# A change to a kernel

A Trainium2 kernel in raw Bass. Each change is traced through the code before it is run; then its result is given, and at the end why.

## The inputs

The reference program's inputs, by name, type and shape:

~~~text
x: float32 [8, 256, 256]
ctx_1024: float32 [8, 120, 256]
L0_attn_Wq: float32 [256, 1024]
L0_attn_Wk: float32 [256, 1024]
L0_attn_Wv: float32 [256, 1024]
L0_attn_Wo: float32 [1024, 256]
L0_attn_bo: float32 [256]
L0_xattn_Wq: float32 [256, 256]
L0_xattn_Wk: float32 [256, 256]
L0_xattn_Wv: float32 [256, 256]
L0_xattn_gru_wih: float32 [768, 256]
L0_xattn_gru_whh: float32 [768, 256]
L0_xattn_gru_bih: float32 [768]
L0_xattn_gru_bhh: float32 [768]
L0_xattn_slot_norm_w: float32 [256]
L0_xattn_input_norm_w: float32 [256]
L0_ffn_gate_w: float32 [256, 8]
L0_ffn_gate_b: float32 [8]
L0_ffn_sh_w1: float32 [256, 1024]
L0_ffn_sh_b1: float32 [1024]
L0_ffn_sh_w2: float32 [1024, 256]
L0_ffn_sh_b2: float32 [256]
L0_ffn_ew1: float32 [8, 256, 1024]
L0_ffn_eb1: float32 [8, 1024]
L0_ffn_ew2: float32 [8, 1024, 256]
L0_ffn_eb2: float32 [8, 256]
~~~

## The kernel

This version passes the check below. Parts that the changes do not touch are left out, as marked.

~~~python
import itertools
from contextlib import ExitStack
import concourse.bass as bass
from concourse import mybir
F32 = mybir.dt.float32
F16 = mybir.dt.float16
BF16 = mybir.dt.bfloat16
U32 = mybir.dt.uint32
I32 = mybir.dt.int32
ALU = mybir.AluOpType
ACT = mybir.ActivationFunctionType
AX = mybir.AxisListType.X
P = 128
WS = 64.0
# ... lines 15 to 20 left out
HILO = ((0, 0), (0, 1), (1, 0))
def split_matmuls(pe, out, pairs, first=True, last=True, **kw):
    products = [(w[i], x[j]) for w, x in pairs for i, j in HILO]
    for n, (w, x) in enumerate(products):
        mm = pe.matmul(out, w, x, start=first and n == 0, stop=last and n == len(products) - 1, **kw)
    return mm
def decoder_layer(nc, a, out):
    PE, SC, VE, PO, SY = nc.tensor, nc.scalar, nc.vector, nc.gpsimd, nc.sync
    NB, S, D = a["x"].shape
    M = a["ctx_1024"].shape[1]
    INNER = a["L0_attn_Wq"].shape[1]
    HD = 64
    E, _, I = a["L0_ffn_ew1"].shape
    T = NB * S
    NT, DC, IC = T // P, D // P, I // P
    PAIRS = INNER // P
    ITEMS = NB * PAIRS
    DOUBLES = PAIRS // 2
    STAGES = NB * DOUBLES
    G3 = 3 * D
    GT = 512
    NG = T // GT
    BG = GT // S
    ITERS = 3
    STEPS = ITERS * NG
    TG = GT // P
    NTILE = 2 * T // P + E - 1
    SCALE = float(HD) ** -0.5
    XSCALE = float(D) ** -0.5
    top = ExitStack()
    with top:
        def sb(ctx, name, shape, dt=F32):
            return ctx.enter_context(nc.sbuf_tensor(name, shape, dt))
        def sem(name):
            return top.enter_context(nc.semaphore(name))
        STAGED = 3
        ps = top.enter_context(nc.psum_tensor("ps", [P, 8, 512], F32))
        ident = sb(top, "ident", [P, P])
        ones = sb(top, "ones", [P, P])
        one_f16 = sb(top, "one_f16", [P, 1], F16)
# ... lines 61 to 66 left out
        xT = sb(top, "xT", [P, NG, 2, DC, GT], F16)
        slots = sb(top, "slots", [P, NG, DC, GT])
        sw = sb(top, "sw", [P, 8 * I], F16)
        xg = sb(top, "xg", [P, 2, D + 2])
        gw = sb(top, "gw", [P, DC, E])
        gwh = [sb(top, f"gw_{i}", [P, DC, E], F16) for i in range(2)]
# ... lines 73 to 84 left out
        def batch_xT(i, b):
            return xT[:, b * S // GT, i, :, b * S % GT:b * S % GT + S]
        def part(t, at, n, dt=F32):
            v = t if t.dtype == dt else t.bitcast(dt)
            size = 2 if dt == F16 else 4
            return v[:, at // size:at // size + n]
        sw_flat = sw[:, :]
        slots_flat = slots[:, :, :, :].rearrange("p g c t -> p (g c t)")
# ... lines 93 to 97 left out
        halves = nc.dram_tensor("halves", [PIECES, P, 2 * I], F16, kind="Internal").ap()
# ... lines 99 to 122 left out
        wn = [part(sw_flat, 6 * I * i, 6 * D).rearrange("p (g n) -> p g n", n=D) for i in range(2)]
        wk, wq = (part(sw_flat, 12 * I + 2 * I * i, DC * D).rearrange("p (c n) -> p c n", c=DC) for i in range(2))
        wv = part(slots_flat, 4 * NB * D, DC * D).rearrange("p (c n) -> p c n", c=DC)
        ctxt = part(slots_flat, 0, NB * D).rearrange("p (b n) -> p b n", b=NB)
        xw_in = sem("xw_in")
        NLOAD = 10
        def context_loads():
# ... lines 130 to 141 left out
            for n, (dst, src) in enumerate(loads):
                SY.dma_start(dst, src, allow_slow_non_contiguous=n >= 6).then_inc(xw_in, 16)
        held = ExitStack()
        whh = [sb(held, f"whh{i}", [P, DC, G3], F16) for i in range(2)]
        kq = [sb(held, f"kq{i}", [P, DC, NB * M], F16) for i in range(2)]
        b_tz = sb(held, "b_tz", [P, 6])
        snw = sb(held, "snw", [P, DC])
        ssc = sb(held, "ssc", [P, NB])
        rc = sb(held, "rc", [P, NB])
        wst = [sb(held, f"wst{i}", [P, DC * INNER]) for i in range(4)]
        wqkv = [sb(held, f"wqkv{i}", [P, DC, 3, INNER], F16) for i in range(2)]
        wihT = part(wst[0], 0, DC * G3).rearrange("p (c n) -> p c n", c=DC)
        sqc = part(wst[1], 0, D)
        wb = part(wst[2], 0, DC * G3).rearrange("p (c n) -> p c n", c=DC)
        wa = part(wst[2], 4 * DC * G3, DC * D).rearrange("p (c n) -> p c n", c=DC)
        pnT = part(wst[3], 0, DC * NB * M).rearrange("p (c n) -> p c n", c=DC)
        wbh = [part(wst[0], 2 * DC * G3 * i, DC * G3, F16).rearrange("p (c n) -> p c n", c=DC) for i in range(2)]
        pnh = [part(wst[1], 2 * DC * NB * M * i, DC * NB * M, F16).rearrange("p (c n) -> p c n", c=DC) for i in range(2)]
        vw = [w[:, :, :, :].rearrange("p c k n -> p (c k n)").rearrange("p (b n) -> p b n", b=NB) for w in wqkv]
# ... lines 161 to 163 left out
        half = NB * M // 2
        TURNS, CONTEXTS, FOLDS, KEYS = 6, 10, 14, 18
        SHARES_MADE = KEYS + 2 * (NG - 1)
        VW_SHARES = 2 * NB
        def prep_tensor(n):
# ... lines 169 to 180 left out
            elif n < CONTEXTS:
                ch, k = (n - TURNS) // 2, (n - TURNS) % 2
                if n == TURNS:
                    PE.wait_ge(c_scaled, NB)
                for at in range(NB // 2):
                    mm = PE.transpose(bank[:, at * M:at * M + M], ctxt[0:M, k * NB // 2 + at, ch * P:ch * P + P],
# ... lines 187 to 210 left out
        def prep_scalar(n, bank):
            SC.wait_ge(xw_mm, n + 1)
            SC.copy(slots[:, (n - KEYS) // 2, (n - KEYS) % 2, :], ps[:, bank, :]).then_inc(h_out, 1)
        def prep_vector(n):
            bank = ps[:, 6, :]
            VE.wait_ge(xw_mm, n + 1)
            if n < TURNS:
# ... lines 218 to 225 left out
                else:
                    VE.tensor_scalar(cols(whh[0]), src, WS, None, ALU.mult).then_inc(xw_hi, 1)
                    VE.wait_ge(xw_hi, s + 1)
                    VE.scalar_tensor_tensor(cols(whh[1]), src, WS, cols(whh[0]), ALU.mult,
                                            ALU.subtract).then_inc(xw_out, 1)
# ... lines 231 to 241 left out
            else:
                d, k = (n - FOLDS) // 2, (n - FOLDS) % 2
                m = slice(k * half, (k + 1) * half)
                VE.tensor_scalar(kq[0][:, d, m], bank[:, 0:half], snw[:, d:d + 1], None, ALU.mult).then_inc(xw_hi, 1)
                VE.wait_ge(xw_hi, 5 + n - FOLDS + 1)
                VE.scalar_tensor_tensor(kq[1][:, d, m], bank[:, 0:half], snw[:, d:d + 1], kq[0][:, d, m], ALU.mult,
                                        ALU.subtract).then_inc(xw_out, 1)
        def context_biases():
# ... lines 250 to 254 left out
            VE.tensor_scalar(snw[:, :], nw[:, 1, :], XSCALE * WS, None, ALU.mult).then_inc(bias_done, 1)
            VE.wait_ge(bias_done, 4)
        def context_squares(b):
            if b == 0:
                SC.wait_ge(xw_in, 16 * NLOAD)
                SC.wait_ge(w_lo, 10)
            else:
                SC.wait_ge(c_sq, b)
            SC.activation(sqc[0:M, :], ctxt[0:M, b, :], ACT.Square, accum_out=ssc[0:M, b:b + 1]).then_inc(c_sq, 1)
        def context_mean():
            VE.wait_ge(c_sq, NB)
            VE.tensor_scalar(ssc[0:M, :], ssc[0:M, :], 1.0 / D, RMS_EPS, ALU.mult, ALU.add).then_inc(c_eps, 1)
        def context_root():
            PO.wait_ge(c_eps, 1)
            PO.tensor_tensor(rc[0:M, :], ssc[0:M, :], powh[0:M, 0:NB], ALU.pow).then_inc(c_made, 1)
        def context_scale(b):
            VE.wait_ge(c_made, 1)
            VE.tensor_scalar(ctxt[0:M, b, :], ctxt[0:M, b, :], rc[0:M, b:b + 1], None, ALU.mult).then_inc(c_scaled, 1)
        FOLDED = [(wb, wbh, r, slice(0, G3), WS) for r in range(DC)] + [
            (pnT, pnh, r, slice(k * half, (k + 1) * half), 1.0) for k in range(2) for r in range(DC)]
        FOLDED_AT = {26: (0,), 27: (1,), 28: (2,), 29: (3, 4), 30: (5,)}
        def folded_high(q):
            src, parts, r, cols, scale = FOLDED[q]
            if q == 0:
                PO.wait_ge(xw_out, FOLDS)
            PO.tensor_scalar(parts[0][:, r, cols], src[:, r, cols], scale, None, ALU.mult).then_inc(c_made, 1)
        def folded_low(q):
            src, parts, r, cols, scale = FOLDED[q]
            VE.wait_ge(c_made, 1 + q + 1)
            VE.scalar_tensor_tensor(parts[1][:, r, cols], src[:, r, cols], scale, parts[0][:, r, cols], ALU.mult,
                                    ALU.subtract).then_inc(xw_out, 1)
        def vw_bank(i):
            return (6, 0, 2, 3, 1, 2, 3, 1, 0)[i] if i <= 2 * 4 else i % 4
        def vw_tensor(i):
            b, k = i // 2, i % 2
            before = [q for q in range(i) if vw_bank(q) == vw_bank(i)]
            if before:
                PE.wait_ge(vw_lo, before[-1] + 1)
            elif i == 0:
# ... lines 294 to 300 stand in the diff
                PE.wait_ge(o_hi, STAGES)
                PE.wait_ge(o_lo, STAGES)
            rows, cols = slice(b * M, (b + 1) * M), slice(k * 3 * P, (k + 1) * 3 * P)
            mm = split_matmuls(PE, ps[0:M, vw_bank(i), 0:3 * P], [
                ([pnh[h][:, r, rows] for h in range(2)], [wbh[h][:, r, cols] for h in range(2)]) for r in range(DC)])
            mm.then_inc(vw_mm, 1)
        def vw_part(i, h):
            return vw[h][0:M, i // 2, i % 2 * 3 * P:(i % 2 + 1) * 3 * P]
        def vw_high(i):
            SC.wait_ge(vw_mm, i + 1)
            SC.copy(vw_part(i, 0), ps[0:M, vw_bank(i), 0:3 * P]).then_inc(vw_hi, 1)
        def vw_low(i):
            VE.wait_ge(vw_hi, i + 1)
            VE.tensor_tensor(vw_part(i, 1), ps[0:M, vw_bank(i), 0:3 * P], vw_part(i, 0), ALU.subtract).then_inc(vw_lo, 1)
        sh = [[part(wst[2 + g], 2 * DC * GT * i, DC * GT, F16).rearrange("p (c n) -> p c n", c=DC) for i in range(2)]
              for g in range(2)]
        sq = part(wst[2], 4 * DC * GT, DC * GT).rearrange("p (c n) -> p c n", c=DC)
        sqs = part(wst[3], 4 * DC * GT, GT)
# ... lines 319 to 332 left out
        def high_part(n):
# ... lines 334 to 339 left out
            SC.copy(sh[n % NG][0][:, :, :], slots[:, n % NG, :, :]).then_inc(h_hi, 1)
# ... lines 341 to 373 left out
        def low_part(n):
# ... lines 375 to 377 left out
            VE.tensor_tensor(sh[n % NG][1][:, :, :], slots[:, n % NG, :, :], sh[n % NG][0][:, :, :],
                             ALU.subtract).then_inc(h_lo, 1)
# ... lines 380 to 382 left out
                VE.wait_ge(r_pow, n)
            VE.tensor_scalar(msq[:, :], ps[:, 6, 0:TG], 1.0 / (D if n < WHOLE else D * SQ_UP), RMS_EPS, ALU.mult,
                             ALU.add).then_inc(r_msq, 1)
        def slot_root(n):
            PO.wait_ge(r_msq, meaned(n))
            if n >= 1:
                PO.wait_ge(rb_mm, n)
            PO.tensor_tensor(rms[:, :], msq[:, :], powh[:, 0:TG], ALU.pow).then_inc(r_pow, 1)
        p_out = [sem(f"p_out{u}") for u in range(STAGED)]
        with ExitStack() as c:
# ... lines 393 to 399 stand in the diff
            oT = [sb(c, f"oT{i}", [P, PAIRS, S], F16) for i in range(2)]
            nmx, den, rden = ([sb(c, f"{k}{u}", [P, 4, 2]) for u in range(2)] for k in ("nmx", "den", "rden"))
            bst = sb(c, "bst", [P, 2, 6])
            mv = sb(c, "mv", [P, 2, 2])
            ve = sb(c, "ve", [P, 2])
            rstd = sb(c, "rstd", [P, 2])
            warm = sb(c, "warm", [P, 1])
            piece = [sb(c, f"piece{u}", [P, I]) for u in range(STAGED)]
            parted = [sb(c, f"parted{u}", [P, 2 * I], F16) for u in range(STAGED)]
            bo_in = sem("bo_in")
            p_in = [sem(f"p_in{u}") for u in range(STAGED)]
            p_hi, p_lo = sem("p_hi"), sem("p_lo")
            w_in = [sem(f"w_in{i}") for i in range(4)]
            x_in = [sem(f"x_in{i}") for i in range(3)]
            w_rest, w_hi, w_lo, bo_added = sem("w_rest"), sem("w_hi"), sem("w_lo"), sem("bo_added")
# ... lines 415 to 421 stand in the diff
            nc.all_engine_barrier()
            FIRST, LAST = -2, STAGES
            X_EARLY = 2
            SHARES = PAIRS // 2
            WQ, WK, WV, WO = range(4)
            FIRST_COLS = INNER // 2
            CUTS = ((WQ, 0), (WK, 0), (WV, 0), (WQ, 1), (WK, 1), (WV, 1), (WO, 0), (WO, 1), (WO, 2), (WO, 3))
            HIGH_AT = {-2: (3,), -1: (4, 5), 0: (6,), 1: (7,), 2: (8,), 3: (9,)}
            LOW_AT = {-1: (3, 4), 0: (5, 6), 1: (7,), 2: (8,), 3: (9,)}
            def weight_part(t, n, h):
# ... lines 432 to 434 left out
            def query_tile(t):
                return slice(0, P) if t == 0 else slice(P, 3 * P)
            def batch_ending(j):
                return j // DOUBLES - 1 if j >= DOUBLES and j % DOUBLES == 0 else None
            def batch_turned(j):
                return j // DOUBLES + X_EARLY if j % DOUBLES == 1 and j // DOUBLES + X_EARLY < NB else None
# ... lines 441 to 452 left out
            for j in range(LOW_FROM, STAGES):
                for place, n in enumerate(room(j)):
# ... lines 455 to 476 left out
            def piece_high(q):
# ... lines 478 to 480 left out
                SC.mul(piece_part(q, 0), like_part(q), WS).then_inc(p_hi, 1)
            def piece_low(n):
# ... lines 483 to 489 left out
                VE.scalar_tensor_tensor(share(piece_part(q, 1)), share(like_part(q)), WS, share(piece_part(q, 0)), ALU.mult,
                                        ALU.subtract).then_inc(p_lo, 1)
# ... lines 492 to 533 left out
            def attention_pool():
                def normalise(m, p):
                    u = m % 2
                    PO.wait_ge(recip, 2 * m + p + 1)
                    for h in (2 * p, 2 * p + 1):
                        for t in range(2):
                            r = query_tile(t)
# ... lines 541 to 546 left out
                    PO.tensor_tensor(rows, rows, bo[:, :].unsqueeze(1).broadcast_to((P, 2, D)),
                                     ALU.add).then_inc(bo_added, 1)
                def root(b):
                    PO.wait_ge(y_stat, 5 * (b + 1))
                    PO.tensor_tensor(rstd[:, :], ve[:, :], powh[:, 0:2], ALU.pow).then_inc(y_rstd, 1)
                for j in range(FIRST, LAST + 1):
                    if j >= 0 and j % DOUBLES == 0 and j // DOUBLES < NB:
                        add_bias(j // DOUBLES)
                    if 0 <= j + 1 < STAGES:
                        normalise(j + 1, 0)
                        normalise(j + 1, 1)
                    if batch_ending(j) is not None and j < LAST:
                        root(batch_ending(j))
                    if j == 8:
                        context_root()
                    for q in FOLDED_AT.get(j, ()):
                        folded_high(q)
                square_sums(0)
                root(NB - 1)
                slot_root(0)
                PO.wait_ge(zeroed, 32)
            def attention_tensor():
                def turn_inputs(b):
                    PE.wait_ge(x_in[min(b, 2)], 16)
                    bank = input_bank(b)
                    shares = (b - X_EARLY) * DOUBLES + 1 - SHARES_FROM + 1
                    if shares > 0:
                        PE.wait_ge(xw_out, shares)
                    for ch in range(DC):
                        for t in range(S // P):
                            tr = PE.transpose(ps[:, bank, ch * S + t * P:ch * S + t * P + P],
                                              xs[:, 2 * b + t, ch * P:ch * P + P], ident[:, :])
                    tr.then_inc(x_turned, 1)
                def turn_prob(m):
                    for p in range(2):
                        if m + 1 < STAGES:
                            PE.wait_ge(masked, 8 * (m + 1) + 4 * (p + 1))
                        PE.wait_ge(normed, 8 * m + 4 * (p + 1))
                        for h in (2 * p, 2 * p + 1):
                            for blk in range(3):
                                mm = PE.transpose(ps[:, 2 + h, blk * P:blk * P + P],
                                                  prob[m % 2][:, h, blk * P:blk * P + P], ident[:, :])
                        mm.then_inc(p_turned, 1)
# ... lines 590 to 596 stand in the diff
                    for k in range(2):
                        if n == 0:
                            PE.wait_ge(w_lo, k + 1)
                        if n == PAIRS // 2:
                            PE.wait_ge(w_lo, k + 4)
                        w = [[wqkv[h][:, ch, k, cols] for h in range(2)] for ch in range(DC)]
                        x = [[batch_xT(h, b)[:, ch, :] for h in range(2)] for ch in range(DC)]
                        mm = split_matmuls(PE, ps[:, 0, k * S:(k + 1) * S], list(zip(w, x)))
                    mm.then_inc(qk_mm, 1)
                def scores(m):
# ... lines 607 to 618 stand in the diff
                    PE.wait_ge(v_out, min(m + 2, STAGES))
                    for p in range(2):
                        for t, key, at in ((0, 0, 0), (1, 0, P), (1, 1, 2 * P)):
                            for h in range(2):
                                r = slice(HD * h, HD * h + HD)
                                mm = PE.matmul(ps[r, 1, (2 * p + t) * P:(2 * p + t) * P + P], v_sb[m % 2][:, key, p, r],
                                               pT[:, 2 * p + h, at:at + P], start=key == 0, stop=key == t,
                                               skip_group_check=True)
                    mm.then_inc(o_mm, 1)
                def project_v(m):
                    b, at = m // DOUBLES, m % DOUBLES * 2 * P
# ... lines 630 to 634 left out
                    elif m == 1:
                        PE.wait_ge(v_out, 1)
                    if m == DOUBLES // 2:
                        PE.wait_ge(w_lo, 6)
                    for t in range(S // P):
# ... lines 640 to 663 left out
                for j in range(FIRST, LAST + 1):
                    if 0 <= j + 1 < STAGES:
                        scores(j + 1)
                    if 0 <= j - 1 < STAGES:
                        if j == LAST:
# ... lines 669 to 671 left out
                    if j + 2 < STAGES:
                        project_qk(2 * (j + 2))
                    if share_at(j) is not None:
                        turned = min(X_EARLY + (j + 2) // DOUBLES, NB)
# ... lines 676 to 678 left out
                    if j == LAST:
                        vw_tensor(2)
                        vw_tensor(3)
                    if 0 <= j < STAGES:
                        turn_prob(j)
                    if 0 <= j - 1 < STAGES:
                        output_projection(j - 1)
                    if j + 2 < STAGES:
                        project_qk(2 * (j + 2) + 1)
                    if batch_turned(j) is not None:
# ... lines 689 to 691 left out
                    if 0 <= j + 1 < STAGES:
# ... lines 693 to 696 left out
            def attention_scalar():
                def inputs_high(b):
                    SC.wait_ge(x_turned, b + 1)
                    bank = input_bank(b)
                    SC.copy(batch_xT(0, b),
                            ps[:, bank, :].rearrange("p (c t) -> p c t", c=DC)).then_inc(x_hi, 1)
                def weight_high(i):
# ... lines 704 to 710 left out
                    SC.mul(weight_part(hi, n, h), weight_part(src, n, h), WS).then_inc(w_hi, 1)
                def exponentials(m, p):
                    u = m % 2
                    for h in (2 * p, 2 * p + 1):
                        SC.wait_ge(masked, 8 * m + 2 * (h + 1))
                        for t in range(2):
                            at = prob[u][:, h, query_tile(t)]
                            SC.activation(at, at, ACT.Exp, bias=nmx[u][:, h, t:t + 1], scale=-1.0,
                                          accum_out=den[u][:, h, t:t + 1]).then_inc(exped, 1)
                def queries_keys(n):
# ... lines 721 to 732 stand in the diff
                        SC.wait_ge(o_mm, m - 1)
                    SC.mul(v_sb[m % 2][:, :, :, :], ps[:, 1, :].rearrange("p (t m n) -> p t m n", t=2, m=2),
                           1 / WS).then_inc(v_out, 1)
                def heads_high(m):
                    slot, b = 2 * (m % DOUBLES), m // DOUBLES
                    SC.wait_ge(o_mm, m + 1)
                    if b >= 1:
                        SC.wait_ge(y_mm, (b - 1) * SHARES + slot // 2 + 1)
                    SC.copy(oT[0][:, slot:slot + 2, :].rearrange("p s q -> p (s q)"), ps[:, 1, :]).then_inc(o_hi, 1)
                inputs_high(0)
                weight_high(0)
                weight_high(1)
                inputs_high(1)
                weight_high(2)
                for j in range(FIRST, LAST + 1):
                    if 0 <= j < STAGES:
                        values_out(j)
                    if 0 <= j + 1 < STAGES:
                        exponentials(j + 1, 0)
                    if j == LAST:
                        vw_high(0)
# ... lines 754 to 777 stand in the diff
                    if batch_turned(j) is not None:
                        inputs_high(batch_turned(j))
                squared_slots(0)
                high_part(1)
                vw_high(2)
                vw_high(3)
                squared_slots(1)
                vw_high(4)
            def attention_vector():
                def inputs_low(b):
                    VE.wait_ge(x_hi, b + 1)
                    bank = input_bank(b)
                    VE.tensor_tensor(batch_xT(1, b),
                                     ps[:, bank, :].rearrange("p (c t) -> p c t", c=DC),
                                     batch_xT(0, b), ALU.subtract).then_inc(x_lo, 1)
                def weight_low(i):
                    n, h = CUTS[i]
                    VE.wait_ge(w_hi, i + 1)
                    hi, lo = ((w[:, :, n, :] for w in wqkv) if n < 3 else (w[:, :, :] for w in wo))
                    src = wst[n][:, :].rearrange("p (c n) -> p c n", c=DC if n < 3 else PAIRS)
                    VE.scalar_tensor_tensor(weight_part(lo, n, h), weight_part(src, n, h), WS, weight_part(hi, n, h),
                                            ALU.mult, ALU.subtract).then_inc(w_lo, 1)
                def masks(m, p):
                    u = m % 2
                    VE.wait_ge(s_mm, 2 * m + p + 1)
                    if p == 0 and m >= 2:
                        VE.wait_ge(p_turned, 2 * (m - 1))
                    for h in (2 * p, 2 * p + 1):
                        for t in range(2):
# ... lines 807 to 812 stand in the diff
                    VE.reciprocal(rden[u][:, h, :], den[u][:, h, :]).then_inc(recip, 1)
                def probs_turned(m):
# ... lines 815 to 821 stand in the diff
                    VE.wait_ge(o_hi, m + 1)
                    VE.tensor_tensor(lo, ps[:, 1, :], hi, ALU.subtract).then_inc(o_lo, 1)
                def add_projection(b):
                    rows = xs[:, 2 * b:2 * b + 2, :]
                    VE.wait_ge(bo_added, b + 1)
                    VE.wait_ge(y_mm, SHARES * (b + 1))
                    VE.scalar_tensor_tensor(rows, ps[:, 7, :].rearrange("p (t n) -> p t n", n=D), 1 / WS, rows, ALU.mult,
                                            ALU.add).then_inc(y_added, 1)
                    VE.wait_ge(y_added, b + 1)
                    for t in range(2):
                        VE.bn_stats(bst[:, t, :], xs[:, 2 * b + t, :]).then_inc(y_stat, 1)
                    VE.wait_ge(y_stat, 5 * b + 2)
                    if b >= 1:
                        VE.wait_ge(y_out, 2 * b)
                    for t in range(2):
                        VE.bn_aggr(mv[:, t, :], bst[:, t, :]).then_inc(y_stat, 1)
                    VE.wait_ge(y_stat, 5 * b + 4)
                    VE.tensor_scalar(ve[:, :].unsqueeze(2), mv[:, :, 1:2], LN_EPS, None,
                                     ALU.add).then_inc(y_stat, 1)
                def first_norm(b):
                    VE.wait_ge(y_rstd, b + 1)
                    for t in range(2):
                        row = xs[:, 2 * b + t, :]
                        VE.tensor_scalar(row, row, mv[:, t, 0:1], rstd[:, t:t + 1], ALU.subtract,
# ... lines 846 to 852 left out
                for j in range(FIRST, LAST + 1):
                    if 0 <= j + 1 < STAGES:
                        masks(j + 1, 0)
                        masks(j + 1, 1)
                    if j == LAST:
                        vw_low(0)
                        vw_low(1)
                    for n in low_shares.get((j, 0), ()):
                        piece_low(n)
                    if 0 <= j + 1 < STAGES:
# ... lines 863 to 868 stand in the diff
                        reciprocals(j + 1, 1)
                    if batch_ending(j - 1) is not None and j - 1 < LAST:
                        first_norm(batch_ending(j - 1))
                    share = share_at(j)
                    if share is not None and share < KEYS:
# ... lines 874 to 883 stand in the diff
                        context_biases()
                    if j == 8:
                        context_mean()
                    if 9 <= j < 9 + NB // 2:
                        context_scale(2 * (j - 9))
# ... lines 889 to 896 stand in the diff
                vw_low(3)
                mean_square(0)
                first_norm(NB - 1)
            attention_sync()
            attention_loads()
            constants_pool()
            attention_scalar()
            constants_vector()
            attention_vector()
            attention_tensor()
# ... lines 907 to 952 left out
        def norm_scale(g):
            VE.wait_ge(n_rstd, g + 1)
            for t in range(TG):
                row = xs[:, g * TG + t, :]
                VE.tensor_scalar(row, row, mv2[g % 2][:, t, 0:1], rs2[g % 2][:, t:t + 1], ALU.subtract,
# ... lines 958 to 965 left out
        def norm_high(g):
            SC.wait_ge(n_forth, g + 1)
            SC.copy(xT[:, g, 0, :, :], ps[:, norm_pair(g):norm_pair(g) + 2, :]).then_inc(n_hi, 1)
        def norm_low(g):
            VE.wait_ge(n_hi, g + 1)
            VE.tensor_tensor(xT[:, g, 1, :, :], ps[:, norm_pair(g):norm_pair(g) + 2, :], xT[:, g, 0, :, :],
                             ALU.subtract).then_inc(n_lo, 1)
        def gate_cuts():
            VE.wait_ge(gate_in, 32)
            VE.tensor_scalar(gwh[0][:, :, :], gw[:, :, :], WS, None, ALU.mult).then_inc(gate_cut, 1)
            VE.wait_ge(gate_cut, 1)
            VE.scalar_tensor_tensor(gwh[1][:, :, :], gw[:, :, :], WS, gwh[0][:, :, :], ALU.mult,
                                    ALU.subtract).then_inc(gate_cut, 1)
# ... lines 979 to 987 left out
        def norm_logits(g):
            VE.wait_ge(gate_mm, g + 1)
            VE.scalar_tensor_tensor(lg[:, g * TG:(g + 1) * TG, :],
                                    ps[:, norm_pair(g), 0:TG * E].rearrange("p (t e) -> p t e", e=E), 1 / WS,
# ... lines 992 to 1017 left out
        with ExitStack() as c:
            sh.extend([sb(c, f"s{i}{g}", [P, DC, GT], F16) for i in range(2)] for g in range(2, NG))
            sqh = [sb(c, f"sqs{i}", [P, GT], F16) for i in range(2)]
            rr = sb(c, "rr", [P, GT])
            sc = sb(c, "sc", [P, BG, S])
            ex = sb(c, "ex", [P, BG, S])
            an = sb(c, "an", [P, GT])
            anh = [[sb(c, f"an{i}{u}", [P, GT], F16) for i in range(2)] for u in range(2)]
# ... lines 1026 to 1032 left out
            tr_, tz, hn, t1, t2, nn, dl = (sb(c, k, [P, GT]) for k in ("tr_", "tz", "hn", "t1", "t2", "nn", "dl"))
# ... lines 1034 to 1046 left out
            def slots_tensor():
# ... lines 1048 to 1052 left out
                def context_scores(n):
# ... lines 1054 to 1058 left out
                    for k in range(BG):
                        m = slice((g * BG + k) * M, (g * BG + k + 1) * M)
                        w = [[kq[h][:, ch, m] for h in range(2)] for ch in range(DC)]
                        x = [[sh[g][h][:, ch, k * S:(k + 1) * S] for h in range(2)] for ch in range(DC)]
                        mm = split_matmuls(PE, ps[0:M, 5, k * S:(k + 1) * S], list(zip(w, x)))
                    mm.then_inc(sc_mm, 1)
                def column_sums(n):
# ... lines 1066 to 1070 left out
                    for t in range(TG):
                        k = t * P // S
# ... lines 1073 to 1085 left out
                def from_update(n, bank, chunk, alone):
                    g, u = n % NG, n % 2
                    for k in range(BG):
                        w = [vw[i][0:M, g * BG + k, chunk * P:chunk * P + P] for i in range(2)]
                        x = [anh[u][i][0:M, k * S:(k + 1) * S] for i in range(2)]
                        mm = split_matmuls(PE, ps[:, bank, k * S:(k + 1) * S], [(w, x)], first=alone and k == 0,
# ... lines 1092 to 1173 left out
            def slots_scalar():
                def sums_high(n):
# ... lines 1176 to 1178 left out
                    SC.mul(sqh[0][:, :], sqs[:, :], SQ_UP).then_inc(h_sq, 1)
                def rms_out(n):
# ... lines 1181 to 1183 left out
                    SC.copy(rr[0:M, :], ps[0:M, 4, :]).then_inc(rr_out, 1)
# ... lines 1185 to 1191 left out
                def weights(n):
# ... lines 1193 to 1195 left out
                    SC.copy(anh[n % 2][0][0:M, :], an[0:M, :]).then_inc(an_hi, 1)
                def gate_r(n, ch):
# ... lines 1198 to 1201 left out
                    SC.activation(tr_[:, :], ps[:, 0, :], ACT.Tanh, bias=b_tz[:, ch:ch + 1],
                                  scale=0.5 / WS).then_inc(tr_out, 1)
                def gate_z(n, ch):
# ... lines 1205 to 1208 left out
                    SC.activation(tz[:, :], ps[:, 1, :], ACT.Tanh, bias=b_tz[:, DC + ch:DC + ch + 1],
                                  scale=0.5 / WS).then_inc(tz_out, 1)
                def hidden_n(n, ch):
# ... lines 1212 to 1215 left out
                    SC.activation(hn[:, :], ps[:, 2, :], ACT.Identity, bias=bhh[:, 2 * DC + ch:2 * DC + ch + 1],
                                  scale=0.5 / WS).then_inc(hn_out, 1)
# ... lines 1218 to 1276 left out
            def difference(n, ch):
# ... lines 1278 to 1281 left out
                PO.tensor_tensor(dl[:, :], slots[:, n % NG, ch, :], nn[:, :], ALU.subtract).then_inc(dl_out, 1)
            def slots_pool():
                def weights_low(n):
                    PO.wait_ge(an_hi, n + 1)
                    PO.tensor_tensor(anh[n % 2][1][0:M, :], an[0:M, :], anh[n % 2][0][0:M, :],
                                     ALU.subtract).then_inc(an_lo, 1)
# ... lines 1288 to 1309 left out
            def slots_vector():
                def sums_low(n):
# ... lines 1312 to 1314 left out
                    VE.scalar_tensor_tensor(sqh[1][:, :], sqs[:, :], SQ_UP, sqh[0][:, :], ALU.mult,
                                            ALU.subtract).then_inc(r_msq, 1)
                def scaled_scores(n):
# ... lines 1318 to 1321 left out
                    for k in range(BG):
                        VE.tensor_tensor_reduce(sc[0:M, k, :], ps[0:M, 5, k * S:(k + 1) * S],
                                                rr[0:M, k * S:(k + 1) * S], 1 / WS, LOWEST, ALU.mult, ALU.max,
# ... lines 1325 to 1339 left out
                def weights(n):
# ... lines 1341 to 1345 left out
                    for k in range(BG):
                        cols = slice(k * S, (k + 1) * S)
# ... lines 1348 to 1354 left out
                def candidate(n, ch):
# ... lines 1356 to 1360 left out
                    VE.scalar_tensor_tensor(t2[:, :], ps[:, 3, :], 1 / WS, t1[:, :], ALU.mult,
# ... lines 1362 to 1437 left out
        with ExitStack() as c:
            e1 = sb(c, "e1", [P, E, DC, 2, I], F16)
            e2 = sb(c, "e2", [P, E, IC, 2, D], F16)
            s1c = [part(sw_flat, 4 * I * i, DC * I, F16).rearrange("p (c n) -> p c n", c=DC) for i in range(2)]
            s2c = [part(sw_flat, 8 * I + 4 * I * i, DC * I, F16).rearrange("p (c n) -> p c n", c=IC) for i in range(2)]
            hf = [part(slots_flat, 2 * I * k, GT) for k in range(2)]
            hh = [[part(slots_flat, 4 * I + I * (2 * k + i), GT, F16) for i in range(2)] for k in range(3)]
# ... lines 1445 to 1450 left out
            he = [[part(xT_flat, 2 * I * (2 * u + i), I, F16).rearrange("p (k t) -> p k t", k=IC) for i in range(2)]
                  for u in range(2)]
            zf = part(slots_flat, 10 * I, I)
            xgT = [[part(slots_flat, 14 * I + 2 * D * (2 * u + i), D, F16).rearrange("p (c t) -> p c t", c=DC)
# ... lines 1455 to 1476 left out
            numbers = route(NT).bitcast(F16).rearrange("p (k t) -> p k t", k=2)
            tile_up, tile_of, pos_in = (route(2, NT) for _ in range(3))
            ramps = reused[:, 0:P + 2 * NT + 1].bitcast(I32)
            meant = part(reused, 0, HALF * NTILE, F16).rearrange("p (t n) -> p t n", n=NTILE)
            cmp2 = reused[:, 0:NTILE * E].rearrange("p (t e) -> p t e", e=E)
            at_pos = [part(slots_flat, 12 * I + 2 * I * u, HALF * P, F16).rearrange("p (t n) -> p t n", n=P) for u in range(2)]
            at_tile = [part(slots_flat, 10 * I + I * u, HALF * NTILE, F16).rearrange("p (t n) -> p t n", n=NTILE)
# ... lines 1484 to 1513 left out
            def store_tokens(g):
                SY.wait_ge(n_norm, TG * (g + 1))
                SY.dma_start(rows_x[P + g * GT:P + (g + 1) * GT, 0:D].rearrange("(t p) d -> p t d", p=P),
                             xs[:, g * TG:(g + 1) * TG, :]).then_inc(x_stored, 16)
            BASES = (0, 1, NG - 1, 2)
            def store_base(g):
                SY.wait_ge(O_sum, BASES.index(g) + 1)
                SY.dma_start(back_y[P + g * GT:P + (g + 1) * GT, :].rearrange("(t p) d -> p t d", p=P),
# ... lines 1522 to 1565 left out
            def ffn_pool():
                def hidden_low(m):
# ... lines 1568 to 1570 left out
                    PO.tensor_tensor(hh[m % 3][1], hf[m % 2], hh[m % 3][0], ALU.subtract).then_inc(H_low, 1)
# ... lines 1572 to 1586 left out
            def experts_from(engine, i):
                _, values = nc.values_load_multi_w_load_instructions(
                    tile_e[0:1, i:min(i + LOADED, NTILE)], engines=(engine,), min_val=0, max_val=E - 1,
                    skip_runtime_bounds_check_because="a count of at least zero, cut at E - 1 where it is made",
# ... lines 1591 to 1650 left out
            def ffn_tensor():
# ... lines 1652 to 1674 left out
                for m in range(MF + 2):
# ... lines 1676 to 1679 left out
                    for work in beside.get(m, ()):
# ... lines 1681 to 1690 left out
            def hidden(m):
# ... lines 1692 to 1694 left out
                SC.activation(hf[m % 2], ps[:, late_bank(m), :], ACT.Gelu_apprx_tanh, bias=b1s[:, m % IC:m % IC + 1],
                              scale=1 / WS).then_inc(H_gelu, 1)
# ... lines 1697 to 1699 left out
                SC.copy(hh[m % 3][0], hf[m % 2]).then_inc(H_hi, 1)
# ... lines 1701 to 1723 left out
            def choose_experts():
# ... lines 1725 to 1729 left out
                VE.tensor_tensor(lg, lg, bc(s1), ALU.subtract).then_inc(r_line, 1)
# ... lines 1731 to 1741 left out
                VE.tensor_tensor(w1, d2, bc(m2), ALU.subtract).then_inc(r_line, 1)
# ... lines 1743 to 1768 left out
            def place_rows():
# ... lines 1770 to 1780 left out
                VE.tensor_tensor(first, ends, tiles, ALU.subtract).then_inc(r_line, 1)
# ... lines 1782 to 1797 left out
                VE.tensor_scalar(tile_of, tile_up, ROUND, None, ALU.subtract).then_inc(r_line, 1)
# ... lines 1799 to 1801 left out
            def part_choices(n):
                k, t = n // 2, slice(n % 2 * HALF, (n % 2 + 1) * HALF)
# ... lines 1804 to 1838 left out
            def shared_out(g):
                VE.wait_ge(b_in, 48)
                VE.wait_ge(O_mm, (g + 1) * IC)
                VE.scalar_tensor_tensor(
                    shared[g], ps[:, down_bank(g):down_bank(g) + 2, :].rearrange("p b (t d) -> p (b t) d", d=D),
                    1 / WS, b2s[:, :].unsqueeze(1).broadcast_to((P, TG, D)), ALU.mult, ALU.add).then_inc(O_out, 1)
# ... lines 1845 to 1896 left out
            def experts_pool():
# ... lines 1898 to 1907 left out
                PO.tensor_scalar(ident_up, ident[:, :], WS, None, ALU.mult).then_inc(made, 1)
# ... lines 1909 to 1918 left out
            ident_up = part(routes, 0, P)
            st3 = part(routes, 4 * P, 6 * NT).rearrange("p (t n) -> p t n", n=6)
            mv3 = part(routes, 4 * (P + 6 * NT), 2 * NT).rearrange("p (t n) -> p t n", n=2)
            ve3, rs3, sh3, mn3 = (part(routes, 4 * (P + (8 + k) * NT), NT) for k in range(4))
            def experts_tensor():
                def up_chunk(i, e, k):
# ... lines 1925 to 1927 left out
                    for n, (ch, (h, j)) in enumerate(itertools.product(range(DC), HILO)):
# ... lines 1929 to 1936 left out
                def tile_pair(up, e_up, down, e_down):
                    if up is not None:
                        PE.wait_ge(g_lo, up + 1)
                        PE.wait_ge(g_hi, up + 1)
                    if down is not None:
# ... lines 1942 to 1951 left out
                    for k in range(IC):
                        if up is not None and up >= 2 and k % 4 == 0:
                            PE.wait_ge(U_bias, 2 * (up - 2) + k // 4 + 1)
                        ups = up_chunk(up, e_up, k) if up is not None else iter(())
                        downs = down_chunk(down, e_down, k) if down is not None else iter(())
# ... lines 1957 to 1961 left out
                        if up is not None and k % 4 == 3:
                            last_up.then_inc(U_mm, 1)
                    if down is not None:
# ... lines 1965 to 2002 left out
            def experts_scalar():
                def turned(i):
# ... lines 2005 to 2007 left out
                    SC.copy(xgT[i % 2][0], ps[:, 7, 0:D].rearrange("p (c t) -> p c t", c=DC)).then_inc(g_hi, 1)
                def front(i):
                    for q in range(2):
                        z = zf[:, q * GT:(q + 1) * GT]
# ... lines 2012 to 2018 left out
                    SC.copy(he[i % 2][0], zf.rearrange("p (k t) -> p k t", k=IC)).then_inc(U_hi, 1)
# ... lines 2020 to 2040 left out
            def experts_vector():
                def turned(i):
# ... lines 2043 to 2045 left out
                    VE.tensor_tensor(xgT[i % 2][1], ps[:, 7, 0:D].rearrange("p (c t) -> p c t", c=DC), xgT[i % 2][0],
                                     ALU.subtract).then_inc(g_lo, 1)
                    u, col = i % 2, slice(i, i + 1)
# ... lines 2049 to 2052 left out
                def biased(i, e):
                    u = i % 2
                    for q in range(2):
                        z = zf[:, q * GT:(q + 1) * GT].rearrange("p (k t) -> p k t", k=4)
# ... lines 2057 to 2060 left out
                        VE.scalar_tensor_tensor(z, ps[:, 2 * u + q, :].rearrange("p (k t) -> p k t", k=4), 1 / WS,
                                                bias, ALU.mult, ALU.add).then_inc(U_bias, 1)
                def hidden_low(i):
                    VE.wait_ge(U_hi, i + 1)
                    VE.tensor_tensor(he[i % 2][1], zf.rearrange("p (k t) -> p k t", k=IC), he[i % 2][0],
                                     ALU.subtract).then_inc(U_lo, 1)
                def back(i, e):
# ... lines 2068 to 2074 left out
                    VE.scalar_tensor_tensor(yo[u][:, :], ps[:, 4 + u, D:2 * D], 1 / WS, b2e[:, bass.ds(e, 1), :].squeeze(1),
                                            ALU.mult, ALU.add).then_inc(D_out, 1)
                    VE.wait_ge(D_out, 2 * i + 1)
                    VE.scalar_tensor_tensor(yo[u][:, :], ps[:, 4 + u, 0:D], 1 / WS, yo[u][:, :], ALU.mult,
# ... lines 2079 to 2102 left out
            def late_low(m):
                VE.wait_ge(H_hi, m + 1)
                VE.wait_ge(O_mm, m - 2)
                VE.tensor_tensor(hh[m % 3][1], hf[m % 2], hh[m % 3][0], ALU.subtract).then_inc(H_late, 1)
# ... lines 2107 to 2127 left out
            def combine_vector():
# ... lines 2129 to 2142 left out
                for n in range(TG // CT):
# ... lines 2144 to 2148 left out
                    VE.tensor_scalar(ve3[:, first:first + CT], mv3[:, first:first + CT, 1], LN_EPS * WS * WS, None,
                                     ALU.add).then_inc(f_stat, 1)
                for n in range(TG // CT):
                    VE.wait_ge(f_rstd, FOUR_ROOTED * FOURS + n + 1)
                    for t in range(EARLY + CT * n, EARLY + CT * n + CT):
                        VE.tensor_scalar(xs[:, t, :], sums(t), mv3[:, t, 0:1], rs3[:, t:t + 1], ALU.subtract,
                                         ALU.mult).then_inc(f_late, 1)
            def combine_pool():
                for q in range(FOURS):
                    u = slice(TG * q, TG * q + TG)
# ... lines 2159 to 2165 left out
                for n in range(TG // CT):
                    u = slice(EARLY + CT * n, EARLY + CT * n + CT)
# ... lines 2168 to 2204 left out
~~~

## The check

Each version is built for the chip and then run in the instruction-level simulator with its race detector on. The run must end, and the outputs must be finite and agree with the reference within bounds. A version can fail by a data race, a semaphore race, a deadlock, NaN or inf, wrong values, a read of memory that it has not written, or a refusal by the build. The simulator fills memory that was never written with NaN and refuses most reads of bytes that still belong to an earlier tile.

## Change 1, to the kernel above

~~~diff
--- before.py
+++ after.py
@@ -294,7 +294,7 @@
                 PE.wait_ge(h_out, SHARES_MADE - KEYS)
                 PE.wait_ge(xw_out, KEYS + len(FOLDED))
             elif i == 1:
-                PE.wait_ge(qk_out, ITEMS)
+                PE.wait_ge(qk_lo, ITEMS)
             elif i < 4:
                 PE.wait_ge(pT_out, 2 * STAGES)
             else:
@@ -393,7 +393,8 @@
             wo = [sb(c, f"wo{i}", [P, PAIRS, D], F16) for i in range(2)]
             bo = sb(c, "bo", [P, D])
             zrow = sb(c, "zrow", [P, D + 2])
-            qk = [part(slots_flat, 4 * 3 * DC * GT + 8 * S * i, 2 * S).rearrange("p (k t) -> p k t", k=2) for i in range(2)]
+            qk = [[part(slots_flat, 4 * 3 * DC * GT + 8 * S * u + 4 * S * i, 2 * S, F16).rearrange("p (k t) -> p k t", k=2)
+                   for i in range(2)] for u in range(2)]
             v_sb = [sb(c, f"v{i}", [P, S // P, 2, P]) for i in range(2)]
             prob = [sb(c, f"prob{i}", [P, 4, 384]) for i in range(2)]
             pT = sb(c, "pT", [P, 4, 384])
@@ -415,7 +416,7 @@
             x_turned, x_hi, x_lo = sem("x_turned"), sem("x_hi"), sem("x_lo")
             qk_mm, v_mm, s_mm, p_turned, o_mm, y_mm = (
                 sem(k) for k in ("qk_mm", "v_mm", "s_mm", "p_turned", "o_mm", "y_mm"))
-            qk_out, v_out, masked, exped = (sem(k) for k in ("qk_out", "v_out", "masked", "exped"))
+            qk_hi, qk_lo, v_out, masked, exped = (sem(k) for k in ("qk_hi", "qk_lo", "v_out", "masked", "exped"))
             recip, normed, pT_out, o_hi, o_lo = (
                 sem(k) for k in ("recip", "normed", "pT_out", "o_hi", "o_lo"))
             y_added, y_stat, y_rstd, y_out = (sem(k) for k in ("y_added", "y_stat", "y_rstd", "y_out"))
@@ -590,7 +591,7 @@
                 def project_qk(n):
                     b, cols = n // PAIRS, slice(n % PAIRS * P, n % PAIRS * P + P)
                     if n >= 1:
-                        PE.wait_ge(qk_out, n)
+                        PE.wait_ge(qk_lo, n)
                     if n % PAIRS == 0:
                         PE.wait_ge(x_hi, b + 1)
                         PE.wait_ge(x_lo, b + 1)
@@ -607,12 +608,13 @@
                     if m >= 2:
                         PE.wait_ge(pT_out, 2 * (m - 1))
                     for p in range(2):
-                        PE.wait_ge(qk_out, 2 * m + p + 1)
+                        PE.wait_ge(qk_lo, 2 * m + p + 1)
                         for t in range(2):
-                            for h in range(2):
-                                r = slice(HD * h, HD * h + HD)
-                                mm = PE.matmul(ps[:, 2 + 2 * p + h, query_tile(t)], qk[p][r, 0, t * P:t * P + P],
-                                               qk[p][r, 1, 0:(t + 1) * P], start=True, stop=True)
+                            for n, (i, j) in enumerate(HILO):
+                                for h in range(2):
+                                    r = slice(HD * h, HD * h + HD)
+                                    mm = PE.matmul(ps[:, 2 + 2 * p + h, query_tile(t)], qk[p][i][r, 0, t * P:t * P + P],
+                                                   qk[p][j][r, 1, 0:(t + 1) * P], start=n == 0, stop=n == len(HILO) - 1)
                         mm.then_inc(s_mm, 1)
                 def weigh_values(m):
                     PE.wait_ge(pT_out, 2 * (m + 1))
@@ -721,12 +723,12 @@
                     SC.wait_ge(qk_mm, n + 1)
                     if n >= 2:
                         SC.wait_ge(s_mm, n - 1)
-                    SC.mul(qk[n % 2][:, :, :], ps[:, 0, :].rearrange("p (k t) -> p k t", k=2), 1 / WS).then_inc(qk_out, 1)
+                    SC.mul(qk[n % 2][0][:, :, :], ps[:, 0, :].rearrange("p (k t) -> p k t", k=2), 1 / WS).then_inc(qk_hi, 1)
                 def probs_turned(m):
                     SC.wait_ge(p_turned, 2 * m + 2)
                     if m >= 1:
                         SC.wait_ge(o_mm, m)
-                    SC.copy(pT[:, 2:4, :], ps[:, 4:6, 0:384]).then_inc(pT_out, 1)
+                    SC.copy(pT[:, 1:4, :], ps[:, 3:6, 0:384]).then_inc(pT_out, 1)
                 def values_out(m):
                     SC.wait_ge(v_mm, m + 1)
                     if m >= 2:
@@ -754,24 +756,23 @@
                         vw_high(1)
                     if 0 <= j - 1 < STAGES:
                         heads_high(j - 1)
-                    if j <= 0:
+                    if j + 2 < STAGES:
                         queries_keys(2 * (j + 2))
                     if 0 <= j + 1 < STAGES:
                         exponentials(j + 1, 1)
-                    if 0 < j < STAGES - 2:
-                        queries_keys(2 * (j + 2))
                     if 0 <= j < STAGES:
                         probs_turned(j)
                     for q in high_at.get(j, ()):
                         piece_high(q)
-                    if SHARES <= j < 2 * SHARES:
-                        context_squares(2 * (j - SHARES))
-                        context_squares(2 * (j - SHARES) + 1)
+                    if 0 <= j < NB:
+                        context_squares(j)
                     if share_at(j) is not None and share_at(j) >= KEYS:
                         prep_scalar(share_at(j), 6)
+                    if j < 0:
+                        queries_keys(2 * (j + 2) + 1)
                     for i in HIGH_AT.get(j, ()):
                         weight_high(i)
-                    if j + 2 < STAGES:
+                    if 0 <= j < STAGES - 2:
                         queries_keys(2 * (j + 2) + 1)
                     if j == LAST - 1:
                         high_part(0)
@@ -807,6 +808,10 @@
                             r = query_tile(t)
                             VE.tensor_tensor_reduce(prob[u][:, h, r], ps[:, 2 + h, r], mask[:, r], -SCALE, HIGHEST,
                                                     ALU.add, ALU.min, nmx[u][:, h, t:t + 1]).then_inc(masked, 1)
+                def queries_keys(n):
+                    VE.wait_ge(qk_hi, n + 1)
+                    VE.scalar_tensor_tensor(qk[n % 2][1][:, :, :], ps[:, 0, :].rearrange("p (k t) -> p k t", k=2), 1 / WS,
+                                            qk[n % 2][0][:, :, :], ALU.mult, ALU.subtract).then_inc(qk_lo, 1)
                 def reciprocals(m, p):
                     u, h = m % 2, slice(2 * p, 2 * p + 2)
                     VE.wait_ge(exped, 8 * m + 4 * (p + 1))
@@ -815,7 +820,7 @@
                     VE.wait_ge(p_turned, 2 * m + 1)
                     if m >= 1:
                         VE.wait_ge(o_mm, m)
-                    VE.tensor_copy(pT[:, 0:2, :], ps[:, 2:4, 0:384]).then_inc(pT_out, 1)
+                    VE.tensor_copy(pT[:, 0, :], ps[:, 2, 0:384]).then_inc(pT_out, 1)
                 def heads_low(m):
                     slot = 2 * (m % DOUBLES)
                     hi, lo = (oT[i][:, slot:slot + 2, :].rearrange("p s q -> p (s q)") for i in range(2))
@@ -863,6 +868,8 @@
                         reciprocals(j + 1, 0)
                     if 0 <= j - 1 < STAGES:
                         heads_low(j - 1)
+                    if j + 2 < STAGES:
+                        queries_keys(2 * (j + 2))
                     if 0 <= j < STAGES:
                         probs_turned(j)
                     if 0 <= j + 1 < STAGES:
@@ -874,10 +881,16 @@
                         prep_vector(share)
                     for q in FOLDED_AT.get(j - 1, ()):
                         folded_low(q)
+                    if j < 0:
+                        queries_keys(2 * (j + 2) + 1)
                     for i in LOW_AT.get(j, ()):
                         weight_low(i)
                     for n in low_shares.get((j, 1), ()):
                         piece_low(n)
+                    if batch_ending(j) is not None and j < LAST:
+                        add_projection(batch_ending(j))
+                    if 0 <= j < STAGES - 2:
+                        queries_keys(2 * (j + 2) + 1)
                     for n in low_shares.get((j, 2), ()):
                         piece_low(n)
                     if j == 5:
@@ -889,8 +902,6 @@
                         context_scale(2 * (j - 9) + 1)
                     if batch_turned(j) is not None:
                         inputs_low(batch_turned(j))
-                    if batch_ending(j) is not None and j < LAST:
-                        add_projection(batch_ending(j))
                 low_part(0)
                 add_projection(NB - 1)
                 vw_low(2)
~~~

### Trace

1. Diff hunks in order.
- `vw_tensor`: for `i == 1` the wait on `qk_out` becomes one on `qk_lo`, same count ITEMS.
- Buffers: `qk` becomes two slots, each a high and a low F16 part, in `slots_flat`.
- Semaphores: `qk_out` is replaced by `qk_hi` and `qk_lo`.
- `project_qk` (bank 0) and `scores` (banks 2 to 5): waits move to `qk_lo`; scores become three HILO products.
- Scalar `queries_keys`: writes the high part and increments `qk_hi`.
- `probs_turned`: the scalar engine takes banks 3 to 5, the vector engine bank 2 only.
- Scalar loop: places of `queries_keys` move; `context_squares` moves from two per trip at `SHARES <= j < 2 * SHARES` to one per trip at `0 <= j < NB`.
- Vector engine: a new `queries_keys` writes the low part and increments `qk_lo`, with calls in the loop; `add_projection` in the loop moves earlier.

2. Sizes. `ps[:, 0, k * S:(k + 1) * S]` for two k in 512 columns gives S = 256. `ps[:, bank, :]` viewed with c = DC and t = S gives DC = 2, D = 256. `wb` plus `wa` need 1536 + 512 = 2048 floats in `wst[2]`, which has `DC * INNER`; with FOLDED_AT keys reaching 30, INNER = 1024 is consistent. Then PAIRS = 8, DOUBLES = 4, SHARES = 4; NB = 8 gives STAGES = 32, ITEMS = 64. The steps below that matter need only NB at least 1 and SHARES = 4.

3. Does the new `qk` layout overlap itself? Old slot i: 8·256·i = 2048·i bytes, 512 F32 = 2048 bytes. New: 2048·u + 1024·i, 512 F16 = 1024 bytes. Slots occupy [0,1024), [1024,2048), [2048,3072), [3072,4096) from the same base. The same 4096 bytes are covered, with no overlap.

4. Is `qk` ordered between its writers and readers? For n = 2 the scalar engine waits `s_mm >= 1`, so scores of pair 0 have finished with slot 0. The vector write waits `qk_hi >= 3`, which follows that. Scores wait `qk_lo >= 2*m + p + 1`, and each `qk_lo` increment follows its own `qk_hi`. Both halves are therefore present before reading.

5. Bank 0: the scalar engine reads after `qk_mm >= n + 1`, the vector engine reads after `qk_hi >= n + 1`, and `project_qk(n+1)` waits `qk_lo >= n + 1`. The three accesses are serial, so no collision. The vector operation has one PSUM tensor input and one F16 SBUF input, and an F16 output in SBUF: legal.

6. Scores: for one bank `2 + 2 * p + h` and one t, three matmuls run with `start` on n = 0 and `stop` on n = 2. Interleaving over h goes to different banks. t = 1 begins after t = 0 has closed, and its columns are P to 3P. A start clears bits of the whole bank, not data, and the t = 0 sums are complete by then. The sums hold.

7. `probs_turned`: the scalar engine copies banks 3 to 5 after `p_turned >= 2*m + 2`, which covers all four heads. The vector engine copies bank 2 after `p_turned >= 2*m + 1`, which covers heads 0 and 1. Two increments per m remain, so counts such as `2 * (m + 1)` still fit.

8. Early trips of `queries_keys`. At j = -2 the scalar engine does 0, then 1 before `weight_high(3)`; the vector engine does 0, then 1. PE issues `project_qk(0)`, waits `qk_lo >= 1`, then `project_qk(1)`. At j = -1 items 2 and 3 go the same way; `scores(0)` needs `qk_lo >= 2`, already given at j = -2. At j = 0 PE issues `project_qk(4)`, which needs `w_lo >= 5`, and `weight_low(4)` stands at j = -1. No cycle appears here.

9. `add_projection` first runs in the loop at j = 4 and needs `y_mm >= 4`. PE gives that at `output_projection(3)`, in its j = 4 trip before `project_qk(13)`. The later vector `queries_keys(13)` is not required by it. That placement is consistent.

10. `context_squares`: what does its first call now wait for? For b = 0 the lines are `SC.wait_ge(xw_in, 16 * NLOAD)` and `SC.wait_ge(w_lo, 10)`. The call is now `if 0 <= j < NB: context_squares(j)`, so b = 0 falls at j = 0. It used to fall at j = SHARES = 4.

11. Who brings `w_lo` to 10? `weight_low(i)` increments it by 1, and CUTS has ten entries, i = 0 to 9. LOW_AT is `{-1: (3, 4), 0: (5, 6), 1: (7,), 2: (8,), 3: (9,)}`; entries 0 to 2 must run outside this table. The tenth increment is thus `weight_low(9)`, in the vector engine's trip j = 3. It waits `VE.wait_ge(w_hi, i + 1)`, that is `w_hi >= 10`.

12. Who brings `w_hi` to 10? `weight_high` on the scalar engine: 0, 1, 2 before the loop, then HIGH_AT `{-2: (3,), -1: (4, 5), 0: (6,), 1: (7,), 2: (8,), 3: (9,)}`. In trip j = 0 the line `for i in HIGH_AT.get(j, ())` comes after the `context_squares(j)` line. When the scalar engine reaches the wait, `w_hi` is 6 (items 0 to 5).

13. Can anything else release it? The vector engine can complete `weight_low(5)` at j = 0, making `w_lo` 6, then stops at `weight_low(6)`, which needs `w_hi >= 7`. The scalar engine is stopped at `w_lo >= 10`, before `weight_high(6)`. The wait sits in the scalar engine's own in-order stream; the Trainium skill's PSUM page describes its queue as strict FIFO, so `weight_high(6)` cannot pass it. Other printed uses of `w_lo` are waits only, and PE's waits (`k + 1`, `k + 4`, 6) count it by weight piece, so no extra increments fit. The cycle is closed on every schedule.

14. In the earlier placement at j = 4 the scalar engine had already issued `weight_high(9)` at j = 3, so the same wait could be met. The wait exists because `sqc` lies in `wst[1]`, the staging of a weight. Whether `xw_in` can reach 160 at that point is in omitted lines and is not needed.

15. Weighing. The split of `qk`, the bank sharing and the moved projection close in steps 3 to 9. The moved squares put a wait for all ten weight pieces ahead of four of the scalar engine's own pieces, 6 to 9. The forecast is that the scalar engine stops in trip j = 0, the vector engine stops at `weight_low(6)`, and the rest waits behind them: a deadlock, certain on any timing.

Verdict before the run: it deadlocks (chance of passing: 3 in 100).

### Result

The version deadlocked.

~~~text
DeadlockException: Deadlock detected!
simulate(): machine quiescent with 46 timeline(s) still parked — deadlock:
  core 0 I-1354: parked on SemWait { wait: SyncWait { sync_type: semaphore, id: 142, ant_name: Some("w_hi"), wait_mode: sem_ge_imm, wait_value: Some(7), wait_reg: None }, receive_overhead_ns: 7 }
  core 0 I-2702: parked on SemWait { wait: SyncWait { sync_type: semaphore, id: 155, ant_name: Some("qk_lo"), wait_mode: sem_ge_imm, wait_value: Some(6), wait_reg: None }, receive_overhead_ns: 29 }
~~~

## Trying a fix

Steps 10 to 13 found it. The `w_hi` wait for 7 is `weight_low(6)`; the `qk_lo` wait for 6 is `scores(2)`, behind it. The list shows 2 of 46 waiters. Squares must follow trip 3 but finish before `context_mean` at j = 8, so the pairs return.

~~~diff
--- before.py
+++ after.py
@@ -765,6 +765,7 @@
                     for q in high_at.get(j, ()):
                         piece_high(q)
-                    if 0 <= j < NB:
-                        context_squares(j)
+                    if SHARES <= j < 2 * SHARES:
+                        context_squares(2 * (j - SHARES))
+                        context_squares(2 * (j - SHARES) + 1)
                     if share_at(j) is not None and share_at(j) >= KEYS:
                         prep_scalar(share_at(j), 6)
~~~

In trip 4 the scalar engine has issued all ten `weight_high` calls, and `weight_low(9)` in the vector trip 3 needs nothing later, so `w_lo` reaches 10. Trips 4 to 7 give eight squares, enough for `context_mean` in trip 8. The `qk` split and the earlier `add_projection` never ran this far, and the left-out lines of `output_projection` and `room` could hide a second fault; the traced orders make that the smaller risk. Chance of passing: 87 in 100.

The patched version passed the check.

The run confirms that the deadlock is gone with the `qk` split and the earlier `add_projection` kept; it tests neither alone, and the patched version was not run on a chip. The patch cures the fault and gives up the move of the squares to one per trip from j = 0. One per trip from `SHARES` would need `context_mean`, `context_root` and `context_scale` moved later, with `PE.wait_ge(c_scaled, NB)` still met in the trip of its share, which left-out lines set; this was not run. "Eight squares, enough" rests on NB = 8, which the shape of `x` sets.

## Why change 1 failed

A wait in an engine's in-order stream can be met only by increments that need nothing issued later in that stream. The rule comes from the code's waits plus the Trainium skill's PSUM page: ScalarE and VectorE queues are strict FIFO. Before the change, `SHARES <= j < 2 * SHARES` kept `SC.wait_ge(w_lo, 10)` within this rule by putting the first square behind the last `weight_high`. A chip would hang on the same waits (not run).

The trace in hindsight. The forecast of a deadlock was right by the right cause, and steps 10 to 13 decided it. Step 11's "entries 0 to 2 must run outside this table" rests on left-out lines, and step 2's INNER = 1024 is an inference; SHARES = 4 hangs on it. Step 13 puts the scalar engine at `w_lo >= 10`, but `xw_in` is awaited first, its loads are left out, and the two printed waiters do not include the scalar engine's own; at either wait `weight_high(6)` stays behind it. Step 14's reason for the wait is an inference that does not account for the ten: the pieces staged in `wst[1]` are `CUTS[1]` and `CUTS[4]`, which a wait for 5 would cover. The first result settles that the stop is reached; it shows nothing about steps 3 to 9 beyond the trips that it ran. The patched version keeps the lines that those steps trace and passes the check. The trace named no second fault, and the run of the patched version showed none.

To carry over. When a wait is moved earlier in one engine's in-order stream, or work that it needs is moved later, count the awaited semaphore at the wait and check that no increment still needed depends, directly or through other engines, on work that same engine issues later.
